# A change to a kernel

A Trainium2 kernel in raw Bass. Each change is traced through the code before it is run; then its result is given, and at the end why.

## The inputs

From the reference program:

~~~python
kernel_name = 'mk_lm_tower_d2_tok_ids768_r4_0ce7c9'
~~~

The reference program's inputs, by name, type and shape:

~~~text
x: int32 [4, 1024]
L0_tok_weight: float32 [192, 50257]
L0_attn_W_qkv: float32 [12, 16, 48]
L0_attn_b_qkv: float32 [12, 48]
L0_attn_W_out: float32 [192, 192]
L0_attn_b_out: float32 [192]
L0_ffn_router_w: float32 [192, 8]
L0_ffn_router_b: float32 [8]
L0_ffn_w1: float32 [8, 192, 512]
L0_ffn_w2: float32 [8, 192, 512]
L0_ffn_w3: float32 [8, 512, 192]
L1_attn_w_qkv: float32 [576, 192]
L1_attn_b_qkv: float32 [576]
L1_attn_w_proj: float32 [192, 192]
L1_attn_b_proj: float32 [192]
L1_attn_projection: float32 [64, 16]
L1_ffn_w_router: float32 [8, 192]
L1_ffn_expert_bias: float32 [8]
L1_ffn_Wg: float32 [8, 384, 192]
L1_ffn_Wu: float32 [8, 384, 192]
L1_ffn_Wd: float32 [8, 192, 384]
L1_ffn_sg: float32 [384, 192]
L1_ffn_su: float32 [384, 192]
L1_ffn_sd: float32 [192, 384]
~~~

## The kernel

This version passes the check below. Parts that the changes do not touch are left out, as marked.

~~~python
from contextlib import ExitStack, contextmanager
import numpy as np
import concourse.bass as bass
from concourse import mybir
F32 = mybir.dt.float32
BF16 = mybir.dt.bfloat16
I32 = mybir.dt.int32
U32 = mybir.dt.uint32
ALU = mybir.AluOpType
ACT = mybir.ActivationFunctionType
AX = mybir.AxisListType
P = 128
D = 192
DB = D - P
B, S = 4, 1024
T = B * S
NT = T // P
CT = 4
CHUNK = CT * P
TB = S // P
H, HD = 12, 16
GH = 4
NG = H // GH
# ... lines 24 to 36 left out
START = 1
CHUNKS = NT // CT
# ... lines 39 to 45 left out
    def take(self, started, from_zero=()):
        made = [self.nc.alloc_semaphore(n) for n in (*started, *from_zero)]
        self.by_name.update(zip((*started, *from_zero), made))
        self.waiting = made[:len(started)]
        return made
# ... lines 51 to 56 left out
        for sem in self.waiting:
# ... lines 58 to 61 left out
def numbered(names, n):
    return [f"{name}{i}" for name in names.split() for i in range(n)]
class Chain:
    def __init__(self, eng, sem, per_turn=0, turn=0):
        self.eng, self.sem, self.base, self.n, self.per_turn = eng, sem, turn * per_turn, 0, per_turn
    def __call__(self, ins):
        self.n += 1
        ins.then_inc(self.sem, 1)
        self.eng.wait_ge(self.sem, START + self.base + self.n)
def sems(new_sem, names):
    return {n: new_sem(n) for n in names.split()}
def layer_norm_stats(nc, dve, link, tiles, stats, mv, var_eps, var_ready):
    dve.nop(nofuse=True)
    for j, tile in enumerate(tiles):
        last = nc.vector.bn_stats(stats[:, j, :], tile)
    link(last)
    dve.nop(nofuse=True)
    for j in range(len(tiles)):
        last = nc.vector.bn_aggr(mv[:, j, :], stats[:, j, :])
    link(last)
    nc.vector.tensor_scalar(var_eps, mv[:, :, 1], EPS, None, ALU.add).then_inc(var_ready, 1)
def layer_norm_apply(nc, link, tiles, normed, mv, var_eps, std, tmp):
    link(nc.vector.reciprocal(tmp, std))
    link(nc.vector.tensor_tensor(tmp, tmp, var_eps, ALU.mult))
    link(nc.vector.tensor_tensor(tmp, tmp, std, ALU.add))
    link(nc.vector.tensor_scalar(tmp, tmp, 0.5, None, ALU.mult))
    link(nc.vector.reciprocal(tmp, tmp))
    for j, tile in enumerate(tiles):
        last = nc.vector.tensor_scalar(normed[:, j, :], tile, mv[:, j, 0:1], tmp[:, j:j + 1],
                                       ALU.subtract, ALU.mult)
    return last
def pipeline(eng, turns, start, step, finish):
    def turn(i):
        step((1, i), (0, i), (0, i + 1))
        step((0, i + 1), (1, i), (1, i + 1))
    start()
    step((0, 0), None, (1, 0))
    with eng.Fori(0, turns - 1) as i:
        turn(i)
    step((1, turns - 1), (0, turns - 1), None)
    finish()
# ... lines 103 to 107 left out
    main, rest, order = ((s.q_main, s.q_rest, Q_STACK), (s.k_main, s.k_rest, K_STACK))[which]
# ... lines 109 to 114 left out
    for which in range(2):
        for odd in range(2):
            load_stack(eng, s, b, g, which, odd)
def embed_and_project(nc, a, s):
    with ExitStack() as ctx:
        new_sem = s.semaphores
        def sb(name, shape, dt=F32):
            return ctx.enter_context(nc.sbuf_tensor("ep_" + name, shape, dt))
        h, v_nat, ps = s.h, s.v_nat, s.psum
# ... lines 124 to 130 left out
        stats = sb("stats", [P, 2, CT, 6])
        mv = sb("mv", [P, 2, CT, 2])
        var_eps = sb("var_eps", [P, 2, CT])
        std = sb("std", [P, 2, CT])
        tmp = sb("tmp", [P, 2, CT])
# ... lines 136 to 141 left out
        two = {n: [new_sem(f"ep_{n}{u}") for u in range(2)] for n in
               ("var", "std", "xn", "xt_ps", "xt", "v_ps", "high", "middle", "low")}
# ... lines 144 to 146 left out
        PS_XA, PS_XB, PS_QK, PS_V = 0, 1, 2, 5
# ... lines 148 to 199 left out
                layer_norm_stats(nc, dve, link, tiles, stats[:, u], mv[:, u], var_eps[:, u], two["var"][u])
# ... lines 201 to 224 left out
        def _(act):
# ... lines 226 to 248 left out
            def copy_v(c, half):
                k, u = divmod(c, 2)
                act.wait_ge(two["v_ps"][u], START + 2 * k + half + 1)
                first = c * CT + 2 * half
# ... lines 253 to 275 left out
            def transpose(c):
                k, u = divmod(c, 2)
                pe.wait_ge(two["xn"][u], START + k + 1)
                if c:
                    k0, u0 = divmod(c - 1, 2)
                    pe.wait_ge(two["xt"][u0], START + 2 * (k0 + 1))
                for j in range(CT):
                    nc.tensor.transpose(ps[:, PS_XA, j * P:(j + 1) * P], xn[:, u, j, 0:P], s.ident[:])
                    last = nc.tensor.transpose(ps[0:DB, PS_XB, j * P:(j + 1) * P], xn[:, u, j, P:D], s.ident[:])
                last.then_inc(two["xt_ps"][u], 1)
# ... lines 286 to 307 left out
def softmax_attention(nc, a, s):
    with ExitStack() as ctx:
        new_sem = s.semaphores
        def sb(name, shape, dt=F32):
            return ctx.enter_context(nc.sbuf_tensor("sa_" + name, shape, dt))
        ps, v_nat, attn = s.psum, s.v_nat, s.attn
        HALF = 512
        SLOTS = 3
        OUT = 4 + SLOTS
        STEPS = 2 * TB
        W = 32
        IT = HALF // P
        q_main, q_rest, k_main, k_rest, loaded = s.q_main, s.q_rest, s.k_main, s.k_rest, s.loaded
        v_ext = sb("v_ext", [P, NG, TB, GH, W])
        probs = sb("probs", [P, 2, GH, HALF])
# ... lines 323 to 329 stand in the diff
        unread = sb("unread", [P, 2, 2, HALF], BF16)
        count_up = sb("count_up", [P, P], I32)
        max_dram = nc.dram_tensor("max_rows_dram", [NG, GH * TB, P], BF16, kind="Internal").ap()
        def per_group(name):
            return [new_sem(f"sa_{name}{g}") for g in range(NG)]
        max_stored, max_loaded, v_ready = map(per_group, ("max_stored", "max_loaded", "v_ready"))
        scores_done, exp_done, pv_done, max_done = map(per_group, ("scores_done", "exp_done", "pv_done", "max_done"))
        ring_full = [new_sem(f"sa_ring_full{r}") for r in range(SLOTS)]
        ring_free = [new_sem(f"sa_ring_free{r}") for r in range(SLOTS)]
        out_copied = [new_sem(f"sa_out_copied{r}") for r in range(2)]
        inv_done, out_done, v_init, ones_row, constants = (
            new_sem("sa_" + n) for n in ("inv_done", "out_done", "v_init", "ones_row", "constants"))
        negated, lowest, differences, plain, relus, joined, rows_turned, rows_taken = (new_sem("sa_" + n) for n in (
# ... lines 343 to 345 left out
        GROUPS = B * NG
        UNITS = GH * TB * 2
        PER = UNITS // STEPS
        AHEAD = 6
# ... lines 350 to 353 left out
        PAIRS = GH // 2 * TB
        ROWS = PAIRS + 2
        before = pairs_of(0, 0, PAIRS) + pairs_of(1, 0, 2) + ["rows"] + pairs_of(1, 2, AHEAD)
        joins = [i for i in range(len(before)) if i != ROWS]
        RING0 = 0
        def split_units(n, st):
            if st < STEPS - AHEAD:
                return max_units(n + 1, (AHEAD + st) * PER, (AHEAD + st + 1) * PER) if n + 1 < GROUPS else []
            k = st - (STEPS - AHEAD)
            return max_units(n + 2, k * PER, (k + 1) * PER) if n + 2 < GROUPS else []
        def tail_units(n, st):
            tail = []
            if st == 1 and n > 0:
                tail.append(("out", n - 1, 1))
# ... lines 368 to 379 stand in the diff
        def taken(unit):
# ... lines 381 to 387 stand in the diff
                row = odd * DB + MAX_ROW
                sp.dma_start(q_rest[row:row + 1, g, :, :], rows[odd]).then_inc(max_loaded[g], 16)
        @block.sync
        def _(sp):
            for g in range(1, NG):
                load_stacks(sp, s, 0, g)
# ... lines 394 to 405 stand in the diff
                    for u in range(2):
                        sp.wait_ge(s.parts_sent[u], START + 4 * 16 * (b + 2))
                    load_stacks(sp, s, b + 1, g)
        @block.gpsimd
        def _(pool):
# ... lines 411 to 413 left out
            nc.gpsimd.memset(v_ext[:, :, :, :, HD:HD + 1], 1.0).then_inc(v_init, 1)
# ... lines 415 to 440 left out
            def divide(n, half):
                b, g = divmod(n, NG)
                pool.wait_ge(inv_done, START + 2 * n + half + 1)
                heads = turned[:, half, :].rearrange("p (i s w) -> p i s w", s=GH, w=W)
                dst = attn[:, b * TB + half * IT:b * TB + (half + 1) * IT, g * GD:(g + 1) * GD]
                nc.gpsimd.tensor_tensor(dst.rearrange("p i (s d) -> p i s d", s=GH), heads[:, :, :, 0:HD],
                                        inv[:, half].unsqueeze(3).to_broadcast([P, IT, GH, HD]), ALU.mult
                                        ).then_inc(out_done, 1)
            for n in range(NG):
                extend_v(n)
            router_constants()
            for n in range(GROUPS):
                for half in range(2):
# ... lines 454 to 459 stand in the diff
                n, hd, qt, half = unit[1:]
                dve.wait_ge(ring_full[r], START + k + 1)
                nc.vector.tensor_reduce(half_max[:, n % NG, hd, qt, half:half + 1], ps[:, 4 + r, :], AX.X,
                                        ALU.max).then_inc(ring_free[r], 1)
            def combine(n, written):
                for sem, count in written:
                    dve.wait_ge(sem, count)
# ... lines 467 to 469 left out
            def invert(n, half):
                dve.wait_ge(*taken(("out", n, half)))
                heads = turned[:, half, :].rearrange("p (i s w) -> p i s w", s=GH, w=W)
                nc.vector.reciprocal(inv[:, half], heads[:, :, :, HD]).then_inc(inv_done, 1)
# ... lines 474 to 483 left out
            for i in joins:
                join(i, *before[i])
# ... lines 486 to 492 stand in the diff
                    n = combine_at[i]
                    combine(n, [taken(order[j]) for j in range(newest[n] - SLOTS + 1, newest[n] + 1)
                                if order[j][0] == "max"])
# ... lines 496 to 503 left out
        def _(act):
            def exps(n, st):
                b, g = divmod(n, NG)
                for pair in range(2):
                    act.wait_ge(scores_done[g], START + 2 * STEPS * b + 2 * st + pair + 1)
                    if pair == 0 and (n > 0 or st >= 2):
                        pn, pst = (n, st - 2) if st >= 2 else (n - 1, STEPS + st - 2)
                        act.wait_ge(pv_done[pn % NG], START + STEPS * (pn // NG) + pst + 1)
                    nc.scalar.activation(probs[:, st % 2, 2 * pair:2 * pair + 2, :], ps[:, 2 * pair:2 * pair + 2, :],
                                         ACT.Exp, scale=SCALE0).then_inc(exp_done[g], 1)
            def copy_out(n, half):
                act.wait_ge(pv_done[n % NG], START + STEPS * (n // NG) + TB * (half + 1))
                nc.scalar.copy(out_t[:, half, :], ps[:, OUT, :]).then_inc(out_copied[half], 1)
            def take_turned(n, half, r, k):
                act.wait_ge(ring_full[r], START + k + 1)
# ... lines 519 to 529 stand in the diff
                    (take_turned if unit[0] == "out" else take_rows)(*unit[1:], *turn(place[unit]))
            def difference_relu(i):
                act.wait_ge(differences, START + joins.index(i) + 1)
                if i >= 2:
# ... lines 534 to 550 stand in the diff
            for i, (n, st) in enumerate(steps):
                exps(n, st)
                if st == 0 and n > 0:
                    copy_out(n - 1, 1)
                if st == TB:
# ... lines 556 to 561 left out
        def _(pe):
            def scores(n, st, pair):
# ... lines 564 to 568 left out
                if (n, st) != (0, 0):
                    pn, pst = (n, st - 1) if st else (n - 1, STEPS - 1)
                    pe.wait_ge(exp_done[pn % NG], START + 2 * STEPS * (pn // NG) + 2 * pst + pair + 1)
# ... lines 572 to 581 left out
            def produce(unit, r, k):
# ... lines 583 to 590 left out
                if kind == "max":
                    hd, qt, half = unit[2:]
                    rows = main_rows_of(hd % 2)
                    last = nc.tensor.matmul(ps[:, 4 + r, :], q_main[rows, g, hd // 2, qt * P:(qt + 1) * P],
# ... lines 595 to 602 stand in the diff
                    for i in range(IT):
                        last = nc.tensor.transpose(ps[:, 4 + r, i * P:(i + 1) * P],
                                                   out_t[:, half, i * P:(i + 1) * P], s.ident[:])
                last.then_inc(ring_full[r], 1)
            def times_v(n, st):
# ... lines 608 to 613 left out
                pe.wait_ge(exp_done[g], START + 2 * STEPS * b + 2 * st + 2)
# ... lines 615 to 618 left out
            def differences_of(i, n, p, qt):
                done = sum(j <= i - 2 for j in joins)
                if (p, qt) == (0, 0):
                    pe.wait_ge(loaded[n], START + 16 * LOADS)
                if qt == 0:
                    pe.wait_ge(negated, START + 2 * n + p + 1)
# ... lines 625 to 631 stand in the diff
                        rows = main_rows_of(odd)
                        last = nc.tensor.matmul(ps[:, bank + odd, :], q_main[rows, n, p, queries], keys[rows],
                                                start=first, stop=not first)
                last.then_inc(differences, 1)
                if i >= 2:
                    pe.wait_ge(joined, START + 2 * done)
# ... lines 638 to 641 left out
                last.then_inc(plain, 1)
            def turn_first_rows(i):
# ... lines 644 to 652 stand in the diff
                else:
                    differences_of(i, *before[i])
# ... lines 655 to 658 left out
            for i, (n, st) in enumerate(steps):
                split, following = split_units(n, st), steps[i + 1:i + 2]
                for pair in range(2):
                    for step in following:
                        scores(*step, pair)
# ... lines 664 to 670 stand in the diff
        new_sem = s.semaphores
        def sb(name, shape, dt=F32):
            return ctx.enter_context(nc.sbuf_tensor("ca_" + name, shape, dt))
# ... lines 674 to 683 stand in the diff
        var_eps = sb("var_eps", [P, 2, CT])
        std = sb("std", [P, 2, CT])
# ... lines 686 to 699 stand in the diff
        def _(sp):
            for dst, src in s.expert_weights:
# ... lines 702 to 787 stand in the diff
            pe.wait_ge(ones, START + 2)
            def transposes(src, bank_a, bank_b):
                for j in range(CT):
# ... lines 791 to 839 stand in the diff
    def __init__(self, a, sb, new_sem, work):
        self.xt = sb("xt", [P, 2, T])
# ... lines 842 to 848 left out
        (self.loaded, self.gate_ps, self.up_ps, self.silu_done, self.up_left, self.g_done, self.down_done,
         self.y_copied, self.y_added) = (new_sem("sh_" + n) for n in (
# ... lines 851 to 860 left out
    full, half = tiles
    return [(full[:, 0], up_a[:, 0]), (full[0:DB, 1], up_a[DB:P, 1]), (full[DB:P, 1], up_b[:, 1]),
            (half[DB:P], up_b[:, 0]), (half[0:DB], up_a[0:DB, 1])]
def shared_up(nc, pe, s, n):
    sh, ps = s.shared, s.psum
    chunk, f = divmod(n, sh.PARTS)
# ... lines 867 to 875 left out
def shared_down(nc, pe, s, n):
    sh, ps = s.shared, s.psum
    chunk, f = divmod(n, sh.PARTS)
# ... lines 879 to 883 left out
        last = nc.tensor.matmul(ps[:, y + j // 2, j % 2 * D:(j % 2 + 1) * D], sh.g[:, n % 2, j * P:(j + 1) * P],
                                sh.down[:, f, :], start=(f == 0 and j % 2 == 0), stop=(f == sh.PARTS - 1),
                                skip_group_check=True)
    last.then_inc(sh.down_done, 1)
def shared_silu(nc, act, s, n):
    sh, ps = s.shared, s.psum
# ... lines 890 to 893 left out
    sh, ps = s.shared, s.psum
# ... lines 895 to 899 left out
def shared_add(nc, dve, s, chunk):
    sh, ps = s.shared, s.psum
    y = sh.banks(chunk * sh.PARTS)[2]
    dve.wait_ge(sh.down_done, START + sh.PARTS * (chunk + 1))
    for half in range(2):
        tiles = s.h[:, chunk * CT + 2 * half:chunk * CT + 2 * half + 2, :]
# ... lines 906 to 910 left out
def route(nc, a, s, layer, k_top):
    with ExitStack() as ctx:
        new_sem = s.semaphores
        def sb(name, shape, dt=F32):
            return ctx.enter_context(nc.sbuf_tensor(f"ro{layer}_" + name, shape, dt))
        NBLK, KT = blocks_of(k_top), k_top * NT
# ... lines 917 to 919 left out
        ps = s.psum
# ... lines 921 to 954 left out
        place = sb("place", [P, KT, E])
# ... lines 956 to 959 left out
             ("chain", "shifted", "exps", "chosen", "ranks", "bias", "blocks_found", "lanes_set", "tiles_set",
              "slots_found", "table")}
# ... lines 962 to 996 left out
        def _(pe):
# ... lines 998 to 1015 left out
            else:
                done = 0
                shared_up(nc, pe, s, shared_units[0])
                for i, n in enumerate(shared_units):
# ... lines 1020 to 1024 left out
                    elif i > RANKS_AFTER + 1:
                        table(done, table_until(i))
                        done = table_until(i)
        @block.scalar
        def _(act):
# ... lines 1030 to 1052 left out
            done = 0
            for i, n in enumerate(shared_units):
# ... lines 1055 to 1058 left out
                if i > RANKS_AFTER + 1:
                    set_tiles(done, table_until(i))
                    done = table_until(i)
# ... lines 1062 to 1064 left out
        def _(dve):
# ... lines 1066 to 1119 left out
            link(nc.vector.tensor_tensor(place[:], place[:], chosen[:].rearrange("p k t e -> p (k t) e"), ALU.mult))
            link(nc.vector.tensor_reduce(place_f[:], place[:], AX.X, ALU.add))
            link(nc.vector.tensor_copy(place_i[:], place_f[:]))
            link(nc.vector.tensor_scalar(place_i[:], place_i[:], P.bit_length() - 1, None, ALU.arith_shift_right))
# ... lines 1124 to 1129 stand in the diff
                    dve.wait_ge(m["table"], START + i - TABLE_BUFS + BATCH)
                nc.vector.tensor_tensor(in_block[:, bufs, :], over(block_f.unsqueeze(1), [P, BATCH, NBLK]),
                                        over(place_block[:, tiles].unsqueeze(2), [P, BATCH, NBLK]), ALU.is_equal
# ... lines 1133 to 1160 left out
def experts(nc, a, s, layer, k_top, x_tokens, y_rows, out):
    with ExitStack() as ctx:
        new_sem = s.semaphores
        def sb(name, shape, dt=F32):
            return ctx.enter_context(nc.sbuf_tensor(f"ex{layer}_" + name, shape, dt))
        F = (F0, F1)[layer]
        FC = F // P
        PAIRS = blocks_of(k_top) // 2
        ROWS = k_top * T
        ps = s.psum
        up_a, up_b, down = s.up_a, s.up_b, s.down
        x = sb("x", [P, 2, D])
        tokens = sb("tokens", [P, 4], U32)
# ... lines 1174 to 1283 left out
            def step(k):
                for u in range(2):
                    activate(k, u)
                    half_weights(k + 1, u)
                copy_x(k + 1)
# ... lines 1289 to 1321 left out
            def step(k, following):
                for u in range(2):
                    product(k, u)
                    if following:
                        full_weights(k + 1, u)
                for u in range(2):
                    take_y(k, u)
# ... lines 1329 to 1430 left out
            def step(k, following):
                w = Weights(k)
                full_rows(k)
                if following:
                    for u in range(2):
                        load_owner(k + 1, u)
                down_project(k, 0, w)
                if following:
                    transpose_x(k + 1)
                down_project(k, 1, w)
                if following:
                    half_rows(k + 1)
# ... lines 1443 to 1464 left out
def relu_attention_and_close(nc, a, s, y_rows):
    with ExitStack() as ctx:
        new_sem = s.semaphores
        def sb(name, shape, dt=F32):
            return ctx.enter_context(nc.sbuf_tensor("ra_" + name, shape, dt))
        h, attn, ps, sh = s.h, s.attn, s.psum, s.shared
# ... lines 1471 to 1474 left out
        PAIRS = H // HEADS
# ... lines 1476 to 1478 left out
        SLOTS = 6
# ... lines 1480 to 1485 left out
        stats = sb("stats", [P, 2, CT, 6])
        mv = sb("mv", [P, 2, CT, 2])
        var_eps = sb("var_eps", [P, 2, CT])
        std = sb("std", [P, 2, CT])
        tmp = sb("tmp", [P, 2, CT])
# ... lines 1491 to 1502 left out
        rows = attn[:, 2 * CT:4 * CT, :].rearrange("p (u j) d -> p u j d", u=2)
# ... lines 1504 to 1506 left out
        rows_ta = sb("rows_ta", [P, 2, CHUNK])
        rows_tb = sb("rows_tb", [DB + 1, 2, CHUNK])
        x2 = s.x2
# ... lines 1510 to 1515 left out
        ones_row, chain2, var2, std2_done, x2_done = (new_sem("rc_" + n) for n in (
            "ones", "chain", "var", "std", "x2"))
# ... lines 1518 to 1528 left out
        order = sum(front(0), [])
# ... lines 1530 to 1545 left out
        at, taken = {}, [0] * SLOTS
        for n, unit in enumerate(order + closing):
# ... lines 1548 to 1605 left out
            def tiles_of(c):
                return [h[:, c * CT + j, :] for j in range(CT)]
# ... lines 1608 to 1748 left out
            def copy_rows(c):
                if c >= 2:
                    act.wait_ge(*full(("po", c - 2, 1)))
                for i, dst in enumerate((rows_ta[:, c % 2, :], rows_tb[0:DB, c % 2, :])):
                    unit = ("rows", c, i)
                    act.wait_ge(*full(unit))
                    nc.scalar.copy(dst, ps[0:(P, DB)[i], bank(unit), :]).then_inc(ring_free[bank(unit)], 1)
            def copy_x2(c):
                for w in range(2):
                    unit = ("x2", c, w)
                    act.wait_ge(*full(unit))
                    nc.scalar.copy(sh.xt[:, w, c * CHUNK:(c + 1) * CHUNK], ps[:, bank(unit), :]
                                   ).then_inc(ring_free[bank(unit)], 1)
            def copy_logits(c):
                unit = ("lg", c, 0)
                act.wait_ge(*full(unit))
                nc.scalar.copy(s.logits[:, c * CT:(c + 1) * CT, :],
                               ps[:, bank(unit), 0:CT * E].rearrange("p (t e) -> p t e", e=E)
                               ).then_inc(ring_free[bank(unit)], 1)
# ... lines 1768 to 1816 left out
        def _(pe):
# ... lines 1818 to 1821 left out
            def transpose(c, w):
                pe.wait_ge(normed, START + c + 1)
                pe.wait_ge(xt_done, START + 2 * c + w)
                for j in range(CT):
                    last = nc.tensor.transpose(ps[:, PS_X, j * P:(j + 1) * P], xn[:, c % 2, j, w * DB:w * DB + P],
                                               s.ident[:])
                last.then_inc(xt_full, 1)
# ... lines 1829 to 1940 left out
            def transpose_rows(c):
                for i in range(2):
                    pe.wait_ge(*left(("out", c, i)))
                transpose_tiles(attn[:, c % 2 * CT:(c % 2 + 1) * CT, :], close_units(c, ["rows"]),
                                (slice(0, P), slice(P, D)))
            def transpose_x2(c):
                pe.wait_ge(x2_done, START + c + 1)
                transpose_tiles(x2[:, c % 2], close_units(c, ["x2"]), (slice(0, P), slice(DB, D)))
# ... lines 1949 to 1963 left out
            def compute_logits(c):
                for w in range(2):
                    pe.wait_ge(*left(("x2", c, w)))
                unit = ("lg", c, 0)
                claim([unit])
                for j in range(CT):
                    toks = slice(c * CHUNK + j * P, c * CHUNK + (j + 1) * P)
                    dst = ps[:, bank(unit), j * E:(j + 1) * E]
                    nc.tensor.matmul(dst, sh.xt[:, 0, toks], wr_a[:], start=True, stop=False)
                    last = nc.tensor.matmul(dst, sh.xt[HIGH, 1, toks], wr_b[HIGH], start=False, stop=True)
                last.then_inc(ring_full[bank(unit)], 1)
# ... lines 1975 to 2072 left out
EMBED = (["ep_" + n for n in ("ids", "weights", "ones", "ident", "qk_ps", "v_left", "link", "pool_link", "rest")]
         + numbered("ep_var ep_std ep_xn ep_xt_ps ep_xt ep_v_ps ep_high ep_middle ep_low", 2),
         numbered("ep_gathered", TB))
ATTENTION = (numbered("sa_max_stored sa_max_loaded sa_v_ready sa_scores_done sa_exp_done sa_pv_done sa_max_done", NG)
# ... lines 2077 to 2084 stand in the diff
def experts_names(layer):
    names = [f"ex{layer}_{n}" for n in ("x_ps", "xt", "half", "gate_ps", "silu", "up_ps", "g", "y_ps", "y", "w_a",
                                        "w_b", "tokens_taken")]
# ... lines 2088 to 2095 left out
def expert_weights(nc, a, s, layer):
    up_a, up_b, down = (a[f"e{layer}_{n}"] for n in ("up_a", "up_b", "down"))
    F = up_a.shape[3]
    with ExitStack() as ctx:
        def sb(name, shape):
            return ctx.enter_context(nc.sbuf_tensor(f"w_e{layer}_{name}", shape, F32))
        s.up_a, s.up_b, s.down = sb("up_a", [P, 2, E, F]), sb("up_b", [P, E, F]), sb("down", [P, E, F // P, D])
        s.expert_weights = up_loads((s.up_a[:], s.up_b[:]), up_a[:, :, 0:E], up_b[:, :, 0:E])
        s.expert_weights.append((s.down[:], down[:, 0:E]))
        s.n_expert_loads = len(s.expert_weights)
        s.experts_loaded = s.semaphores(f"experts{layer}_loaded")
        s.x_saved = [s.semaphores(f"x{layer}_saved{u}") for u in range(2)]
        yield
def tower(nc, a, out):
    with ExitStack() as ctx:
        def sb(name, shape, dt=F32):
            return ctx.enter_context(nc.sbuf_tensor(name, shape, dt))
        def scratch(name, shape, dt=F32):
            return nc.dram_tensor(name, shape, dt, kind="Internal").ap()
        s = Stores()
        s.psum = ctx.enter_context(nc.psum_tensor("psum", [P, 8, 512], F32))
        s.h = sb("h", [P, NT, D])
        s.attn = sb("attn", [P, NT, D])
        s.ident = sb("ident", [P, P])
        s.logits = sb("logits", [P, NT, E])
# ... lines 2121 to 2130 left out
        sem = s.semaphores = Semaphores(nc)
        lasting = sem.take(LASTING)
        sem.following = sem.take(*EMBED)
        engines = (nc.sync, nc.scalar, nc.vector, nc.tensor)
        for n, started in enumerate(lasting + sem.waiting):
            engines[n % len(engines)].sem_inc(started, START)
        nc.all_engine_barrier()
        s.out_weights, s.relu_weights = sem("out_weights"), sem("relu_weights")
        s.loaded = [sem(f"stacks_loaded{g}") for g in range(NG)]
        s.parts_sent = [sem(f"ep_sent{u}") for u in range(2)]
        with (nc.sbuf_tensor("v_nat", [P, NT, D], F32) as s.v_nat,
              nc.sbuf_tensor("q_main", [P, NG, GH // 2, S], BF16) as s.q_main,
              nc.sbuf_tensor("q_rest", [P, NG, GH // 2, S], BF16) as s.q_rest,
              nc.sbuf_tensor("k_main", [P, NG, GH // 2, S], BF16) as s.k_main,
              nc.sbuf_tensor("k_rest", [P, NG, GH // 2, S], BF16) as s.k_rest,
              nc.sbuf_tensor("qk_split", [P, 2, 3, PARTS, CHUNK], BF16) as s.qk_split):
            sem.ahead(*ATTENTION)
# ... lines 2148 to 2154 stand in the diff
            route(nc, a, s, 0, 1)
            sem.ahead(*RELU)
            experts(nc, a, s, 0, 1, s.x_tokens[0], y_rows[0], out)
        with ExitStack() as layer:
            def shared_sb(name, shape):
                return layer.enter_context(nc.sbuf_tensor("sh_" + name, shape, F32))
            s.work = shared_sb("work", [P, H * CHUNK])
            s.shared = SharedExpert(a, shared_sb, sem, s.work)
# ... lines 2163 to 2168 left out
            s.x2 = layer.enter_context(nc.sbuf_tensor("x2_1", [P, 2, CT, D], F32))
            s.x_saved = [sem(f"x1_saved{u}") for u in range(2)]
            sem.ahead(*route_names(1))
            relu_attention_and_close(nc, a, s, y_rows[0])
            with expert_weights(nc, a, s, 1):
                sem.ahead(*experts_names(1))
# ... lines 2175 to 2179 left out
def _layouts(x, L0_tok_weight, L0_attn_W_qkv, L0_attn_b_qkv, L0_attn_W_out, L0_attn_b_out, L0_ffn_router_w,
# ... lines 2181 to 2184 left out
    def rows_of(w, n):
# ... lines 2186 to 2243 left out
~~~

## The check

Each version is built for the chip and then run in the instruction-level simulator with its race detector on. The run must end, and the outputs must be finite and agree with the reference within bounds. A version can fail by a data race, a semaphore race, a deadlock, NaN or inf, wrong values, a read of memory that it has not written, or a refusal by the build. The simulator fills memory that was never written with NaN and refuses most reads of bytes that still belong to an earlier tile.

## Change 1, to the kernel above

~~~diff
--- before.py
+++ after.py
@@ -323,7 +323,7 @@
         out_t = sb("out_t", [P, 2, HALF])
         half_max = sb("half_max", [P, NG, GH, TB, 2])
         row_max = sb("row_max", [P, NG, GH, TB])
-        max_rows = sb("max_rows", [HD, NG, 2, P], BF16)
+        max_rows = sb("max_rows", [GH * TB, NG, P], BF16)
         inv = sb("inv", [P, 2, IT, GH])
         turned = sb("turned", [P, 2, HALF])
         k_neg = sb("k_neg", [P, 2, GH // 2, HALF], BF16)
@@ -368,12 +368,12 @@
             if st == TB + 1:
                 tail.append(("out", n, 0))
             if st == STEPS - AHEAD + 1 and n + 1 < GROUPS:
-                tail += [("rows", n + 1, 0), ("rows", n + 1, 1)]
+                tail.append(("rows", n + 1))
             if st == STEPS - 1 and n == GROUPS - 1:
                 tail.append(("out", n, 1))
             return tail
         steps = [(n, st) for n in range(GROUPS) for st in range(STEPS)]
-        order = [u for n, st in steps for u in split_units(n, st) + tail_units(n, st)]
+        order = [u for n, st in steps for u in split_units(n, st)[:2] + tail_units(n, st) + split_units(n, st)[2:]]
         place = {u: i for i, u in enumerate(order)}
         def turn(i):
             return (RING0 + i) % SLOTS, (RING0 + i) // SLOTS
@@ -381,7 +381,7 @@
             r, k = turn(place[unit])
             return ring_free[r], START + k + 1
         def load_max(sp, g, b):
-            sp.dma_start(max_dram[g].rearrange("(u k) t -> k u t", u=2), max_rows[:, g, :, :]).then_inc(max_stored[g], 16)
+            sp.dma_start(max_dram[g], max_rows[:, g, :]).then_inc(max_stored[g], 16)
             sp.wait_ge(max_stored[g], START + 16 * (b + 1))
             rows = max_dram[g].rearrange("(o s u k) t -> u o s (k t)", o=1, u=2, k=TB)
             for odd in range(2):
@@ -394,12 +394,11 @@
             for dst, src in s.out_loads(a, 0):
                 sp.dma_start(dst, src).then_inc(s.out_weights, 16)
             s.semaphores.make_ready(sp)
-            sp.wait_ge(rows_taken, START + 2)
+            sp.wait_ge(rows_taken, START + 1)
             load_max(sp, 0, 0)
             for n in range(GROUPS - 1):
                 b, g = divmod(n, NG)
-                for u in range(2):
-                    sp.wait_ge(*taken(("rows", n + 1, u)))
+                sp.wait_ge(*taken(("rows", n + 1)))
                 load_max(sp, (n + 1) % NG, (n + 1) // NG)
                 if b + 1 < B:
                     sp.wait_ge(scores_done[g], START + 2 * STEPS * (b + 1))
@@ -454,6 +453,7 @@
                     divide(n, half)
                 if n + NG < GROUPS:
                     extend_v(n + NG)
+            pool.wait_ge(out_done, START + 2 * GROUPS)
         @block.vector
         def _(dve):
             def maximum(unit, r, k):
@@ -486,7 +486,7 @@
                 if i == PAIRS - 1:
                     combine(0, [(joined, START + 2 * PAIRS)])
             newest = {n: max(i for i, u in enumerate(order) if u[:2] == ("max", n)) for n in range(1, GROUPS)}
-            combine_at = {min(newest[n] + SLOTS, place[("rows", n, 0)]): n for n in newest}
+            combine_at = {min(newest[n] + SLOTS, place[("rows", n)]): n for n in newest}
             invert_at = {place[u] + 2 * PER: u[1:] for u in order if u[0] == "out"}
             for i, unit in enumerate(order):
                 if i in combine_at:
@@ -519,11 +519,11 @@
                 if n > 0:
                     act.wait_ge(out_done, START + 2 * n + half - 1)
                 nc.scalar.copy(turned[:, half, :], ps[:, 4 + r, :]).then_inc(ring_free[r], 1)
-            def take_rows(n, u, r, k):
+            def take_rows(n, r, k):
                 act.wait_ge(ring_full[r], START + k + 1)
                 if n >= NG:
                     act.wait_ge(max_stored[n % NG], START + 16 * (n // NG))
-                nc.scalar.activation(max_rows[:, n % NG, u, :], ps[0:HD, 4 + r, 0:P], ACT.Identity, scale=-1.0
+                nc.scalar.activation(max_rows[:, n % NG, :], ps[0:GH * TB, 4 + r, 0:P], ACT.Identity, scale=-1.0
                                      ).then_inc(ring_free[r], 1)
             def take_tail(n, st):
                 for unit in tail_units(n, st):
@@ -534,17 +534,19 @@
                     act.wait_ge(joined, START + 2 * sum(j <= i - 2 for j in joins))
                 bank = 4 * (i % 2)
                 nc.scalar.activation(probs[:, i % 2, 0:2, :], ps[:, bank:bank + 2, :], ACT.Relu).then_inc(relus, 1)
-            for g in range(2):
+            def negate(g):
                 act.wait_ge(loaded[g], START + 16 * LOADS)
                 for p in range(GH // 2):
                     nc.scalar.activation(k_neg[:, g, p, :], k_main[:, g, p, HALF:2 * HALF], ACT.Identity, scale=-1.0
                                          ).then_inc(negated, 1)
+            negate(0)
             for i in range(len(before)):
+                if i == PAIRS - 1:
+                    negate(1)
                 if i == ROWS:
-                    for u in range(2):
-                        act.wait_ge(rows_turned, START + u + 1)
-                        nc.scalar.activation(max_rows[:, 0, u, :], ps[0:HD, 4 * (i % 2) + u, 0:P], ACT.Identity, scale=-1.0
-                                             ).then_inc(rows_taken, 1)
+                    act.wait_ge(rows_turned, START + 1)
+                    nc.scalar.activation(max_rows[:, 0, :], ps[0:GH * TB, 4 * (i % 2), 0:P], ACT.Identity, scale=-1.0
+                                         ).then_inc(rows_taken, 1)
                 else:
                     difference_relu(i)
             act.wait_ge(joined, START + 2 * len(joins))
@@ -595,8 +597,7 @@
                                             k_main[rows, g, hd // 2, half * 512:(half + 1) * 512], start=True, stop=True)
                 elif kind == "rows":
                     heads = row_max[:, g].rearrange("p s t -> p (s t)")
-                    last = nc.tensor.transpose(ps[0:HD, 4 + r, 0:P], heads[:, unit[2] * HD:(unit[2] + 1) * HD],
-                                               s.ident[:])
+                    last = nc.tensor.transpose(ps[0:GH * TB, 4 + r, 0:P], heads, s.ident[:])
                 else:
                     half = unit[2]
                     pe.wait_ge(out_copied[half], START + n + 1)
@@ -625,7 +626,7 @@
                 if i >= 2:
                     pe.wait_ge(relus, START + done)
                 if i == ROWS + 2:
-                    pe.wait_ge(rows_taken, START + 2)
+                    pe.wait_ge(rows_taken, START + 1)
                 bank, queries = 4 * (i % 2), slice(qt * P, (qt + 1) * P)
                 for keys, first in ((k_main[:, n, p, 0:HALF], True), (k_neg[:, n, p, :], False)):
                     for odd in range(2):
@@ -644,9 +645,7 @@
                 pe.wait_ge(max_done[0], START + 1)
                 pe.wait_ge(relus, START + sum(j <= i - 2 for j in joins))
                 heads = row_max[:, 0].rearrange("p s t -> p (s t)")
-                for u in range(2):
-                    nc.tensor.transpose(ps[0:HD, 4 * (i % 2) + u, 0:P], heads[:, u * HD:(u + 1) * HD], s.ident[:]
-                                        ).then_inc(rows_turned, 1)
+                nc.tensor.transpose(ps[0:GH * TB, 4 * (i % 2), 0:P], heads, s.ident[:]).then_inc(rows_turned, 1)
             for i in range(len(before)):
                 if i == ROWS:
                     turn_first_rows(i)
@@ -664,7 +663,7 @@
                 for unit in split[:2]:
                     produce(unit, *turn(place[unit]))
                 times_v(n, st)
-                for unit in split[2:] + tail_units(n, st):
+                for unit in tail_units(n, st) + split[2:]:
                     produce(unit, *turn(place[unit]))
 def close_attention(nc, a, s):
     with ExitStack() as ctx:
@@ -674,10 +673,8 @@
         h, attn, ps = s.h, s.attn, s.psum
         RB = DB + 1
         wo_a, wo_b, wr_a, wr_b = s.wo_a, s.wo_b, s.wr_a, s.wr_b
-        rows = sb("rows", [P, 2, CT, D])
         rows_ta = sb("rows_ta", [P, 2, CHUNK])
         rows_tb = sb("rows_tb", [DB + 1, 2, CHUNK])
-        x2 = s.x2
         x2_t = sb("x2_t", [P, 2, 2, CHUNK])
         stats = sb("stats", [P, 2, CT, 6])
         mv = sb("mv", [P, 2, CT, 2])
@@ -686,14 +683,14 @@
         tmp = sb("tmp", [P, 2, CT])
         weights = s.out_weights
         ones, chain = (new_sem("ca_" + n) for n in ("ones", "chain"))
-        two = {n: [new_sem(f"ca_{n}{u}") for u in range(2)] for n in
-               ("rows", "rows_ps", "rows_act", "out_ps", "var", "std", "x2", "x2_ps", "x2_act", "x2_dve",
-                "logits_ps", "logits", "added")}
+        rows_ps, out_ps, x2_done, x2_ps, logits_ps, logits_copied = (new_sem("ca_" + n) for n in (
+            "rows_ps", "out_ps", "x2", "x2_ps", "logits_ps", "logits"))
+        rows_act, var, std_done, x2_act, x2_dve, added = (new_sem("ca_" + n) for n in (
+            "rows_act", "var", "std", "x2_act", "x2_dve", "added"))
         block = ctx.enter_context(nc.Block(no_gpsimd_drain=True))
         PS_A, PS_B, PS_O, PS_XA, PS_XB, PS_L = 0, 1, 2, 4, 5, 6
-        def tiles_of(chunk, first=0, n=CT):
-            u, k = chunk
-            return bass.ds(k * TB + (u * CT + first), n)
+        def tiles_of(c, first=0, n=CT):
+            return slice(c * CT + first, c * CT + first + n)
         def x2_cols(u, w, rows_of=slice(0, P), j=0, n=CHUNK):
             return x2_t[rows_of, u, w, j:j + n]
         @block.sync
@@ -702,86 +699,70 @@
                 sp.dma_start(dst, src).then_inc(s.experts_loaded, 16)
             s.semaphores.make_ready(sp)
             tokens = s.x_tokens[0].rearrange("(t p) d -> p t d", p=P)
-            with sp.Fori(0, B) as k:
-                for u in range(2):
-                    sp.wait_ge(two["x2"][u], START + k + 1)
-                    sp.dma_start(tokens[:, tiles_of((u, k)), :], x2[:, u]).then_inc(s.x_saved[u], 16)
-        def before(sem, u, k):
-            return (sem[1], START + k) if u == 0 else (sem[0], START + k + 1)
+            for c in range(CHUNKS):
+                sp.wait_ge(x2_done, START + c + 1)
+                sp.dma_start(tokens[:, tiles_of(c), :], attn[:, tiles_of(c), :]).then_inc(s.x_saved[c % 2], 16)
         @block.gpsimd
         def _(pool):
-            def take(u, k):
-                pool.wait_ge(two["rows_ps"][u], START + k)
-                pool.nop(nofuse=True)
-                nc.gpsimd.tensor_copy(rows[:, u], attn[:, tiles_of((u, k)), :]).then_inc(two["rows"][u], 1)
-                pool.wait_ge(two["rows"][u], START + k + 1)
-            def step(this, prev, nxt):
-                if nxt:
-                    take(*nxt)
-            take(0, 0)
             s.semaphores.clear_past()
-            pipeline(pool, B, lambda: None, step, lambda: None)
         @block.vector
         def _(dve):
             nc.vector.memset(rows_tb[DB:DB + 1, :, :], 1.0).then_inc(ones, 1)
             nc.vector.memset(x2_t[DB:DB + 1, :, 1, :], 1.0).then_inc(ones, 1)
-            def copy_x2(u, k):
-                dve.wait_ge(two["x2_ps"][u], START + k + 1)
-                dve.wait_ge(two["logits_ps"][u], START + k)
+            link = Chain(dve, chain)
+            def copy_x2(c):
+                dve.wait_ge(x2_ps, START + c + 1)
+                if c >= 2:
+                    dve.wait_ge(logits_ps, START + c - 1)
                 rows_of = slice(0, DB)
-                nc.vector.tensor_copy(x2_cols(u, 1, rows_of), ps[rows_of, PS_XB, :]).then_inc(two["x2_dve"][u], 1)
-            def copy_logits(u, k):
-                dve.wait_ge(two["logits_ps"][u], START + k + 1)
-                nc.vector.tensor_copy(s.logits[:, tiles_of((u, k)), :],
+                nc.vector.tensor_copy(x2_cols(c % 2, 1, rows_of), ps[rows_of, PS_XB, :]).then_inc(x2_dve, 1)
+            def copy_logits(c):
+                dve.wait_ge(logits_ps, START + c + 1)
+                nc.vector.tensor_copy(s.logits[:, tiles_of(c), :],
                                       ps[:, PS_L, 0:CT * E].rearrange("p (t e) -> p t e", e=E)
-                                      ).then_inc(two["logits"][u], 1)
-            def step(this, prev, nxt):
-                u, k = this
-                link = Chain(dve, chain, 7, 2 * k + u)
+                                      ).then_inc(logits_copied, 1)
+            for c in range(CHUNKS):
+                u = c % 2
                 for half in range(2):
-                    dve.wait_ge(two["out_ps"][u], START + 2 * k + half + 1)
-                    tiles = h[:, tiles_of(this, 2 * half, 2), :]
+                    dve.wait_ge(out_ps, START + 2 * c + half + 1)
+                    tiles = h[:, tiles_of(c, 2 * half, 2), :]
                     nc.vector.tensor_tensor(tiles, tiles, ps[:, PS_O + half, 0:2 * D].rearrange(
-                        "p (t d) -> p t d", d=D), ALU.add).then_inc(two["added"][u], 1)
-                if prev:
-                    copy_x2(*prev)
-                dve.wait_ge(two["added"][u], START + 2 * k + 2)
-                tiles = [h[:, k * TB + (u * CT + j), :] for j in range(CT)]
-                layer_norm_stats(nc, dve, link, tiles, stats[:, u], mv[:, u], var_eps[:, u], two["var"][u])
-                dve.wait_ge(two["std"][u], START + k + 1)
-                dve.wait_ge(two["x2_ps"][u], START + k)
-                dve.wait_ge(s.x_saved[u], START + 16 * k)
-                layer_norm_apply(nc, link, tiles, x2[:, u], mv[:, u], var_eps[:, u], std[:, u],
-                                 tmp[:, u]).then_inc(two["x2"][u], 1)
-                if prev:
-                    copy_logits(*prev)
-            def finish():
-                copy_x2(1, B - 1)
-                copy_logits(1, B - 1)
-            pipeline(dve, B, lambda: None, step, finish)
+                        "p (t d) -> p t d", d=D), ALU.add).then_inc(added, 1)
+                if c:
+                    copy_x2(c - 1)
+                dve.wait_ge(added, START + 2 * c + 2)
+                tiles = [h[:, c * CT + j, :] for j in range(CT)]
+                layer_norm_stats(nc, dve, link, tiles, stats[:, u], mv[:, u], var_eps[:, u], var)
+                dve.wait_ge(std_done, START + c + 1)
+                layer_norm_apply(nc, link, tiles, attn[:, tiles_of(c), :], mv[:, u], var_eps[:, u], std[:, u],
+                                 tmp[:, u]).then_inc(x2_done, 1)
+                if c:
+                    copy_logits(c - 1)
+            copy_x2(CHUNKS - 1)
+            copy_logits(CHUNKS - 1)
         @block.scalar
         def _(act):
-            def copy_rows(u, k):
-                act.wait_ge(two["rows_ps"][u], START + k + 1)
-                act.wait_ge(two["out_ps"][u], START + 2 * k)
-                nc.scalar.copy(rows_ta[:, u, :], ps[:, PS_A, :]).then_inc(two["rows_act"][u], 1)
-                nc.scalar.copy(rows_tb[0:DB, u, :], ps[0:DB, PS_B, :]).then_inc(two["rows_act"][u], 1)
-            def copy_x2(u, k):
-                act.wait_ge(two["x2_ps"][u], START + k + 1)
-                act.wait_ge(two["logits_ps"][u], START + k)
-                nc.scalar.copy(x2_cols(u, 0), ps[:, PS_XA, :]).then_inc(two["x2_act"][u], 1)
-            def step(this, prev, nxt):
-                u, k = this
-                if prev:
-                    copy_x2(*prev)
-                if nxt:
-                    copy_rows(*nxt)
-                act.wait_ge(two["var"][u], START + k + 1)
-                nc.scalar.activation(std[:, u], var_eps[:, u], ACT.Sqrt).then_inc(two["std"][u], 1)
-            def start():
-                act.wait_ge(ones, START + 2)
-                copy_rows(0, 0)
-            pipeline(act, B, start, step, lambda: copy_x2(1, B - 1))
+            def copy_rows(c):
+                act.wait_ge(rows_ps, START + c + 1)
+                if c >= 2:
+                    act.wait_ge(out_ps, START + 2 * (c - 1))
+                nc.scalar.copy(rows_ta[:, c % 2, :], ps[:, PS_A, :]).then_inc(rows_act, 1)
+                nc.scalar.copy(rows_tb[0:DB, c % 2, :], ps[0:DB, PS_B, :]).then_inc(rows_act, 1)
+            def copy_x2(c):
+                act.wait_ge(x2_ps, START + c + 1)
+                if c >= 2:
+                    act.wait_ge(logits_ps, START + c - 1)
+                nc.scalar.copy(x2_cols(c % 2, 0), ps[:, PS_XA, :]).then_inc(x2_act, 1)
+            act.wait_ge(ones, START + 2)
+            copy_rows(0)
+            for c in range(CHUNKS):
+                if c:
+                    copy_x2(c - 1)
+                if c + 1 < CHUNKS:
+                    copy_rows(c + 1)
+                act.wait_ge(var, START + c + 1)
+                nc.scalar.activation(std[:, c % 2], var_eps[:, c % 2], ACT.Sqrt).then_inc(std_done, 1)
+            copy_x2(CHUNKS - 1)
         @block.tensor
         def _(pe):
             pe.wait_ge(weights, START + 64)
@@ -791,49 +772,52 @@
                     nc.tensor.transpose(ps[:, bank_a, j * P:(j + 1) * P], src[:, j, 0:P], s.ident[:])
                     last = nc.tensor.transpose(ps[0:DB, bank_b, j * P:(j + 1) * P], src[:, j, P:D], s.ident[:])
                 return last
-            def transpose_rows(u, k):
-                pe.wait_ge(two["rows"][u], START + k + 1)
-                sem, done = two["rows_act"], 2 * k if u == 0 else 2 * (k + 1)
-                pe.wait_ge(sem[1 - u], START + done)
-                transposes(rows[:, u], PS_A, PS_B).then_inc(two["rows_ps"][u], 1)
-            def transpose_x2(u, k):
-                pe.wait_ge(two["x2"][u], START + k + 1)
-                pe.wait_ge(*before(two["x2_act"], u, k))
-                pe.wait_ge(*before(two["x2_dve"], u, k))
-                transposes(x2[:, u], PS_XA, PS_XB).then_inc(two["x2_ps"][u], 1)
-            def project_out(u, k):
-                pe.wait_ge(two["rows_act"][u], START + 2 * (k + 1))
-                pe.wait_ge(two["added"][1 - u], START + 2 * (k + u))
+            def transpose_rows(c):
+                if c:
+                    pe.wait_ge(rows_act, START + 2 * c)
+                transposes(attn[:, tiles_of(c), :], PS_A, PS_B).then_inc(rows_ps, 1)
+            def transpose_x2(c):
+                pe.wait_ge(x2_done, START + c + 1)
+                if c:
+                    pe.wait_ge(x2_act, START + c)
+                    pe.wait_ge(x2_dve, START + c)
+                transposes(attn[:, tiles_of(c), :], PS_XA, PS_XB).then_inc(x2_ps, 1)
+            def project_out(c):
+                u = c % 2
+                pe.wait_ge(rows_act, START + 2 * (c + 1))
+                if c:
+                    pe.wait_ge(added, START + 2 * c)
                 for half in range(2):
                     for j in range(2):
                         toks = slice((2 * half + j) * P, (2 * half + j + 1) * P)
                         dst = ps[:, PS_O + half, j * D:(j + 1) * D]
                         nc.tensor.matmul(dst, rows_ta[:, u, toks], wo_a[:], start=True, stop=False)
                         last = nc.tensor.matmul(dst, rows_tb[:, u, toks], wo_b[:], start=False, stop=True)
-                    last.then_inc(two["out_ps"][u], 1)
-            def compute_logits(u, k):
-                pe.wait_ge(two["x2_act"][u], START + k + 1)
-                pe.wait_ge(two["x2_dve"][u], START + k + 1)
-                pe.wait_ge(*before(two["logits"], u, k))
+                    last.then_inc(out_ps, 1)
+            def compute_logits(c):
+                u = c % 2
+                pe.wait_ge(x2_act, START + c + 1)
+                pe.wait_ge(x2_dve, START + c + 1)
+                if c:
+                    pe.wait_ge(logits_copied, START + c)
                 for j in range(CT):
                     dst = ps[:, PS_L, j * E:(j + 1) * E]
                     rows_of = slice(0, RB)
                     nc.tensor.matmul(dst, x2_cols(u, 0, slice(0, P), j * P, P), wr_a[:], start=True, stop=False)
                     last = nc.tensor.matmul(dst, x2_cols(u, 1, rows_of, j * P, P), wr_b[rows_of],
                                             start=False, stop=True)
-                last.then_inc(two["logits_ps"][u], 1)
-            def step(this, prev, nxt):
-                project_out(*this)
-                if prev:
-                    transpose_x2(*prev)
-                if nxt:
-                    transpose_rows(*nxt)
-                if prev:
-                    compute_logits(*prev)
-            def finish():
-                transpose_x2(1, B - 1)
-                compute_logits(1, B - 1)
-            pipeline(pe, B, lambda: transpose_rows(0, 0), step, finish)
+                last.then_inc(logits_ps, 1)
+            transpose_rows(0)
+            for c in range(CHUNKS):
+                project_out(c)
+                if c:
+                    transpose_x2(c - 1)
+                if c + 1 < CHUNKS:
+                    transpose_rows(c + 1)
+                if c:
+                    compute_logits(c - 1)
+            transpose_x2(CHUNKS - 1)
+            compute_logits(CHUNKS - 1)
 class SharedExpert:
     PARTS = F1 // P
     LOADS = 6
@@ -1124,6 +1108,9 @@
             link(nc.vector.tensor_copy(place_block[:], place_i[:]))
             link(nc.vector.tensor_scalar(place_slot[:], place_block[:], float(P), None, ALU.mult))
             link(nc.vector.tensor_tensor(place_slot[:], place_f[:], place_slot[:], ALU.subtract))
+            if layer == 0:
+                for u in range(2):
+                    dve.wait_ge(s.x_saved[u], START + 16 * B)
             for i in range(0, KT, BATCH):
                 bufs, tiles = slice(i % TABLE_BUFS, i % TABLE_BUFS + BATCH), slice(i, i + BATCH)
                 if i >= TABLE_BUFS:
@@ -2077,8 +2064,8 @@
              + numbered("sa_ring_full sa_ring_free", 3) + numbered("sa_out_copied", 2)
              + ["sa_" + n for n in ("inv_done", "out_done", "v_init", "ones_row", "constants", "negated", "lowest",
                                     "differences", "plain", "relus", "joined", "rows_turned", "rows_taken")],)
-CLOSE = (["ca_ones", "ca_chain"] + numbered("ca_rows ca_rows_ps ca_rows_act ca_out_ps ca_var ca_std ca_x2 ca_x2_ps "
-                                            "ca_x2_act ca_x2_dve ca_logits_ps ca_logits ca_added", 2),)
+CLOSE = (["ca_" + n for n in ("ones", "chain", "rows_ps", "rows_act", "out_ps", "var", "std", "x2", "x2_ps", "x2_act",
+                              "x2_dve", "logits_ps", "logits", "added")],)
 def route_names(layer):
     return ([f"ro{layer}_{n}" for n in ("chain", "shifted", "exps", "chosen", "ranks", "bias", "blocks_found",
                                         "lanes_set", "tiles_set", "slots_found", "table")],)
@@ -2148,7 +2135,7 @@
             embed_and_project(nc, a, s)
             sem.ahead(*CLOSE)
             softmax_attention(nc, a, s)
-        with expert_weights(nc, a, s, 0), nc.sbuf_tensor("x2_0", [P, 2, CT, D], F32) as s.x2:
+        with expert_weights(nc, a, s, 0):
             sem.ahead(*route_names(0))
             close_attention(nc, a, s)
             sem.ahead(*experts_names(0))
~~~

### Trace

1. The diff in its order.
- `max_rows` goes from [16, NG, 2, P] to [32, NG, P].
- The tail holds one `("rows", n + 1)`. `order` becomes `split[:2] + tail + split[2:]`.
- `load_max` stores `max_rows[:, g, :]`.
- SP waits `rows_taken` START+1 and one `taken(("rows", n + 1))`.
- Pool gains a final `out_done` wait.
- `combine_at` takes the new key, and `take_rows` reads ps[0:32].
- `negate(1)` moves to i = PAIRS-1. The first rows use one bank.
- PE emits one rows transpose, and the tail before `split[2:]`.
- `close_attention` loses `rows` and `x2`, unrolls 8 chunks, uses single semaphores and writes x2 into `attn`.
- `route` layer 0 gains `x_saved` waits before `in_block`.
- CLOSE names shrink, and `x2_0` is gone.

2. Shapes. GH*TB = 32. `heads` is [128, 32] and its transpose [32, 128] fp32, within bank 4+r. `max_dram[g]` is [32, 128], equal to `max_rows[:, g, :]`. The old row u*16+k is the same head*8+tile index that `(o s u k) t` reads back with s = 2. Per partition `max_rows` falls from 1536 to 768 bytes. Both operands start at partition 0.

3. Ring order. PER = 4, STEPS = 16, AHEAD = 6. At (n, 9) the order is m, m, out(n,0), m, m. PE emits split[:2], `times_v`, tail, split[2:], the same sequence, so each `turn(place[unit])` matches production. At (n, 11) it is m, m, rows, m, m.

4. Does `combine` now miss a slot? With newest = N, positions N-2..N are out, m, m; the out is filtered away, so slot (N-2)%3 has no wait. Its last maximum is N-5. All maxima are DVE instructions, and the Trainium skill calls the VectorE queue strict FIFO. The wait for N is on N's own completion; `layer_norm_stats` likewise links only its last of four instructions. Everything written to `half_max` precedes N. No gap.

5. `combine_at`. In a middle group rows sits at N+7 (four units of st 10, two of st 11), so combine runs at N+3. For n+1 = 11 there are no n+2 units: rows is at N+1 and combine at min(N+3, N+1) = N+1, an index in `order`. DVE reaches it without needing rows itself.

6. Can the earlier tail block PE? Position out+3 is now the first split unit of step st+1, before `times_v(st+1)`. ACT must free the slot. `exps(st+1)` needs scores emitted at step st and `pv_done(st-1)`; even `exps(st+2)` needs scores emitted before that split unit and `pv_done(st)`. The out unit needs `out_copied[0]`, copied at st = 8 behind pv 7. `take_turned` needs `out_done` of the same half a group earlier, whose invert is at place+8, long past. The exact place of the `take_tail` call is left out; a call at its own step or the next one closes this. At the end, out(10,0), out(10,1), out(11,0), out(11,1) leave DVE no maxima to block on; the closing inverts are in unchanged left-out lines.

7. Rows consumers. `take_rows(*unit[1:], *turn)` receives (n, r, k), matching the signature. Reuse of `max_rows[:, g]` waits `max_stored` START+16*(n//3). SP's wait on `ring_free[r]` is for the take itself.

8. The prelude. PAIRS = 16, ROWS = 18. PE needs `negated` 1 at i = 0 and 2 at i = 8: both come from `negate(0)`. At i = 16, group 1, p = 0 it needs 3, supplied by `negate(1)` before relu 15. That waits `loaded[1]`, loads SP issues first, with no return path from ACT. Rows 18 use bank 0 after `relus` START+17; one `rows_turned`, one `rows_taken`. PE at i = 20 waits START+1, as does SP. Counts agree.

9. `attn` handoff. Formerly Pool read its own results; now PE reads them. Pool waits `out_done` START+24, and 12 groups × 2 divides give exactly 24, before its block ends. The writes are complete at the barrier.

10. In-place x2. Does apply(c) overwrite `attn` before PE reads it? The path is: transpose_rows(c) → `rows_ps` c+1 → ACT copies → `rows_act` 2c+2 → project_out(c) → `out_ps` 2c+2 → DVE. Ordered. Afterwards PE and SP wait `x2_done` c+1, and nothing in close writes those tiles again.

11. Close by hand.
- c = 0: PE transposes rows 0, projects (out_ps 2), transposes rows 1 after rows_act 2. ACT copies rows 0 and 1, then std. DVE adds, x2_done 1.
- c = 1: PE needs rows_act 4 and added 2, then x2_done 1; rows 2 need rows_act 4; logits 0 need x2_act 1 and x2_dve 1, which ACT and DVE make at c = 1. DVE copies logits 0 last.
- c = 4: ACT copy_rows(5) needs out_ps 8, i.e. project 3, protecting `rows_ta[1]`. copy_x2(3) needs logits_ps 2, logits 1 done, protecting `x2_t[1]`. PE x2(3) needs x2_act 3 and x2_dve 3, so chunk 2 has left banks 4 and 5. project 4 needs added 8.
- End: x2(7), copies 7, logits 7 after logits_copied 7, copy 7. No cycle.

12. Chain counts 7 links per chunk, 56 in all; one object runs n upward with base 0, equal to the old 7*(2k+u). std, tmp and var_eps stay double by c%2, and std_done bounds var_eps.

13. Semaphore names: 14 in CLOSE, 14 `new_sem` calls, the same set. Pool's `clear_past` now comes first; the removed `take(0, 0)` waited only on Pool's own copy and START, giving no order with other engines.

14. DMA saves. Two DMAs may share `x_saved[u]`, and the Trainium skill's DMA page warns that intermediate counts are unsafe then. The printed wait is for START+64, all four stores, so only the full sum matters. Tile ranges c*4 equal the old k*8+u*4.

15. Route. The new wait precedes `in_block` writes, which fits buffers laid over `attn`. Which buffers alias it, and their first writers, are left out; no printed line writes `attn` before that wait.

16. The riskiest access is apply's write into `attn`, closed by `out_ps` and, for the later reuse, by `x_saved` 64. No fault follows from printed lines; the forecast is a pass, with doubt left on unseen aliases in `route`.

Verdict before the run: it passes the check (chance of passing: 84 in 100).

### Result

The version passed the check. It also gave the right result on a Trainium2 chip.

## Why change 1 passed

A near version failed with a data race:

~~~text
RaceCondition: Single-core race (core 0)
READ(attn) without proper synchronization with prior op WRITE(attn) which is Pool instruction #114, but this READ is only synchronized with Pool instructions through #113.
Prior Instruction I-1660 :  PL TensorTensor wait:S[sa_inv_done]>=24 out=[dt.float32@attn_set+4736:[[6144, 128], [192, 4], [1, 64]]] in=[dt.float32@sa_turned_set:[[1024, 128], [32, 16], [1, 16]], dt.float32@sa_inv_set:[[32, 128], [1, 16], [0, 16]]] op=AluOpType.mult  update:S[sa_out_done]++1
[cut]
~~~

From that version to this one:

~~~diff
--- before.py
+++ after.py
@@ -454,4 +454,5 @@
                 if n + NG < GROUPS:
                     extend_v(n + NG)
+            pool.wait_ge(out_done, START + 2 * GROUPS)
         @block.vector
         def _(dve):
~~~

The risky place is the handoff of `attn` from attention to `close_attention`. Before the change Pool itself copied the divided rows (`nc.gpsimd.tensor_copy(rows[:, u], attn[...])`). Now PE transposes `attn[:, tiles_of(c), :]` directly, and its first waits there name no Pool write. The added `pool.wait_ge(out_done, START + 2 * GROUPS)` holds Pool at the end of its attention block until all 24 divides, 12 groups of 2, have completed.

The near version differs only by that line. Its message names a Pool `TensorTensor` with `wait:S[sa_inv_done]>=24`. With START = 1 that is n = 11, half 0. Offset 4736 is 24 × 192 + 128, so tile 24, group 2. The reader was synchronized only through Pool instruction #113, and the write is #114. The message does not name the reader; likely it is the PE transpose of chunk 6. The rule comes from the message, and the Trainium skill agrees: issue by an engine is not completion.

Writing x2 over `attn` holds because apply(c) comes after `out_ps`, which follows PE's transpose of that chunk. Layer 0's route waits for 64 on each `x_saved` before it writes `in_block`.

The trace in hindsight. The forecast was right. Step 9 decided it: the final Pool wait equals the 24 divides, which the near run confirms is needed. Step 6 is false in "out(10,0), out(10,1), out(11,0), out(11,1) leave DVE no maxima": out(10,0) is followed by the last two maxima of group 11; only the other three have none after them. For out(10,0) step 6 is also wrong that out+3 is a split unit of step st+1: there are no group-12 units, so out+3 is the rows unit of (10, 11). It comes later in PE's stream, after `times_v` of that step, so ACT has longer to free the slot and the conclusion stands. Step 6 also rested on the left-out place of `take_tail`, and step 15 on left-out aliases in `route`; the pass settles both for the simulator, and the chip's result was right too. The recounted figures hold: newest + 7 for rows, `relus` START+17, 56 links, 14 names and 64 per `x_saved`.

To carry over. When a block ends with `no_gpsimd_drain=True` and a change moves the first read of a Pool-written buffer from Pool to another engine in the next block, look for a wait or an explicit drain that covers every Pool write, and recount the wait, before the handoff.
